# A change to a kernel

A Trainium2 kernel in raw Bass. Each change is traced through the code before it is run; then its result is given, and at the end why.

## The inputs

The reference program's inputs, by name, type and shape:

~~~text
x: float32 [8, 256, 256]
ctx_2048: float32 [8, 1601, 256]
g_xattn: float32 [2]
g_ffn: float32 [2]
L0_xattn_Wq: float32 [256, 256]
L0_xattn_bq: float32 [256]
L0_xattn_Wkv: float32 [256, 512]
L0_xattn_bkv: float32 [512]
L0_xattn_Wp: float32 [256, 256]
L0_xattn_bp: float32 [256]
L0_ffn_W_r: float32 [8, 256]
L0_ffn_b_r: float32 [8]
L0_ffn_W1: float32 [1024, 256]
L0_ffn_b1: float32 [1024]
L0_ffn_W2: float32 [256, 1024]
L0_ffn_b2: float32 [256]
L0_ffn_A1: float32 [8, 8, 256]
L0_ffn_B1: float32 [8, 1024, 8]
L0_ffn_A2: float32 [8, 8, 1024]
L0_ffn_B2: float32 [8, 256, 8]
L1_xattn_wq: float32 [256, 256]
L1_xattn_bq: float32 [256]
L1_xattn_wkv: float32 [512, 256]
L1_xattn_bkv: float32 [512]
L1_xattn_wp: float32 [256, 256]
L1_xattn_bp: float32 [256]
L1_ffn_gate_w: float32 [1024, 256]
L1_ffn_gate_b: float32 [1024]
L1_ffn_val_w: float32 [1024, 256]
L1_ffn_val_b: float32 [1024]
L1_ffn_out_w: float32 [256, 1024]
L1_ffn_out_b: float32 [256]
~~~

## The kernel

This version passes the check below. Parts that the changes do not touch are left out, as marked.

~~~python
from contextlib import ExitStack
import math
import concourse.bass as bass
from concourse import mybir
F32 = mybir.dt.float32
F16 = mybir.dt.float16
BF16 = mybir.dt.bfloat16
ALU = mybir.AluOpType
ACT = mybir.ActivationFunctionType
AX = mybir.AxisListType
RMAX = bass.bass_isa.ReduceOp.max
P = 128
BANK = 512
HEADS = 16
HD = 16
# ... lines 16 to 33 left out
class Shapes:
    def __init__(self, x_shape, ctx_shape):
        self.B, self.LQ, _ = x_shape
# ... lines 37 to 43 left out
        self.KT = 126
        self.KTILES = (self.NK + self.KT - 1) // self.KT
        self.NE = self.KTILES
        self.KLAST = self.NK - (self.KTILES - 1) * self.KT
        assert 0 < self.KLAST <= self.KT and self.KTILES % 2 == 0
# ... lines 49 to 55 left out
        self.VQ = (self.KTILES + 3) // 4
        self.KT1 = (self.LK + P - 1) // P
        self.K1LAST = self.LK - (self.KT1 - 1) * P
def along(ap, axis, n):
    shape = list(ap.shape)
    return ap.unsqueeze(axis).broadcast_to(shape[:axis] + [n] + shape[axis:])
def on_all_rows(vector):
    return vector.rearrange("(a n) -> a n", a=1).broadcast_to([P, vector.shape[0]])
class Kernel:
# ... lines 65 to 67 left out
    def link(self, eng, ins, sem):
        self.count[id(sem)] = self.count.get(id(sem), 0) + 1
        ins.then_inc(sem, 1)
        eng.wait_ge(sem, self.count[id(sem)])
    def sb(self, ctx, name, shape, dt=F32):
        return ctx.enter_context(self.nc.sbuf_tensor(name, shape, dt))
    def sem(self, ctx, name):
        handle = self.sems.enter_context(self.nc.semaphore(name))
        if self.sems is self.early:
            self.early_sems.append(handle)
        return handle
    def build(self):
        nc, sh = self.nc, self.sh
        with ExitStack() as lasting, ExitStack() as ctx:
# ... lines 82 to 86 left out
            self.onesf = self.sb(ctx, "onesf", [P, P])
# ... lines 88 to 105 left out
            self.d_v0 = dram("d_v0", [HEADS + 1, P, sh.VQ * P], F16)
# ... lines 107 to 156 left out
    def layernorm(self, ctx, tag, xn, extra_loads=None):
# ... lines 158 to 160 left out
            def _(sp):
                if extra_loads:
                    extra_loads(sp)
            @block.vector
            def _(v):
                self.norm_sums(v, nm)
                self.norm_apply(v, nm, xn)
            @block.scalar
            def _(a):
                self.norm_root(a, nm)
# ... lines 171 to 184 left out
            def _(pe):
                for b in range(banks):
                    if b >= 8:
                        pe.wait_ge(taken, before + b - 7)
                    for i in range(per):
                        c, t = jobs[per * b + i]
                        last = pe.transpose(bank(b)[:, i * P:(i + 1) * P], src[:, t, c * P:(c + 1) * P], ident[:, :])
                    last.then_inc(full, 1)
            @block.vector
            def _(v):
                for b in range(banks):
                    c, t = jobs[per * b]
                    v.wait_ge(full, before + b + 1)
                    v.tensor_copy(dst[:, c, t * P:(t + per) * P], bank(b)).then_inc(taken, 1)
                v.wait_ge(taken, before + banks)
# ... lines 200 to 209 left out
            def _(pe):
                for t in range(sh.NT):
                    for c in range(2):
                        ins = pe.matmul(self.PS[:, t // 2, (t % 2) * D:(t % 2 + 1) * D],
                                        srcT[:, c, t * P:(t + 1) * P], W[:, c, :],
                                        start=(c == 0), stop=(c == 1))
                self.link(pe, ins, self.pe)
    def tokens_psum(self):
        return self.PS[:, :, :].rearrange("p b (u d) -> p (b u) d", d=D)[:, 0:self.sh.NT, :]
    def first_queries_second_keys(self):
# ... lines 220 to 227 left out
        with ExitStack() as ctx:
# ... lines 229 to 257 left out
            zeroed, made, ones = self.sem(ctx, "zeroed"), self.sem(ctx, "id_made"), self.sem(ctx, "v1_ones")
# ... lines 259 to 337 left out
            def _(g):
                g.memset(pick[:, :], 0.0).then_inc(zeroed, 1)
                g.memset(self.idf[:, :], 0.0).then_inc(zeroed, 1)
                g.memset(self.idb[:, :], 0.0).then_inc(zeroed, 1)
                g.memset(self.onesf[:, :], 1.0).then_inc(zeroed, 1)
                g.wait_ge(zeroed, 4)
                for i in range(3):
                    g.memset(pick[32 * i:32 * i + 1, :], 1.0).then_inc(zeroed, 1)
                    g.wait_ge(zeroed, 5 + i)
# ... lines 347 to 368 left out
            def _(pe):
# ... lines 370 to 416 left out
                pe.wait_ge(zeroed, 7)
# ... lines 418 to 433 left out
            def _(a):
                def middle(j, m, k0, wd):
                    a.wait_ge(k_rest, j + 1)
                    a.activation(kp[:, m, 1, k0:k0 + wd], kt[:, j % 2, 0:wd], ACT.Copy).then_inc(k_mid, 1)
# ... lines 438 to 448 left out
                def value_tile(b, j, t):
# ... lines 450 to 455 left out
                    a.activation(vv[0:n, slot, t - t0, :, 0:HD], self.PS[0:n, 2 + j % 2, 0:D].rearrange("p (h d) -> p h d", d=HD),
                                 ACT.Copy).then_inc(v_taken, 1)
# ... lines 458 to 476 left out
            def _(v):
# ... lines 478 to 503 left out
                for r in range(NT // 2):
                    v.wait_ge(q_ps, r + 1)
                    v.tensor_tensor(xn[:, 2 * r:2 * r + 2, :], self.PS[:, Q_BANK + r % 4, :].rearrange("p (t d) -> p t d", d=D),
                                    along(bq[:, :], 1, 2), ALU.add).then_inc(q_taken, 1)
# ... lines 508 to 516 left out
                L(v.tensor_tensor(tg, qg, along(st[:, 1, :], 2, HD), ALU.mult))
                L(v.tensor_scalar(ig, tg, ROUND, ROUND, ALU.add, ALU.subtract))
                L(v.tensor_tensor(qg, ig, along(st[:, 0, :], 2, HD), ALU.mult))
# ... lines 520 to 527 left out
    def first_keys(self):
        nc, sh, w = self.nc, self.sh, self.w
        KT, NKT = sh.KT, sh.KTILES
        GT = 2
        NG = NKT // GT
        GW = GT * KT
        self.vctx = ExitStack()
        self.v_raw = self.sb(self.vctx, "v_raw", [P, NKT, D])
        self.v_top = self.sb(self.vctx, "v_top", [P, GT, D])
        with ExitStack() as ctx:
# ... lines 538 to 549 left out
            sk = self.sb(ctx, "k_scales", [P, HEADS, NKT])
# ... lines 551 to 565 left out
            stored = [self.sem(ctx, f"k_stored{i}") for i in range(2)]
            zeroed = self.sem(ctx, "k_zeroed")
# ... lines 568 to 570 left out
            def tiles(g):
                return [(j, min(KT, sh.NK - (g * GT + j) * KT)) for j in range(GT)]
            def spans(g):
                tl = tiles(g)
                return [(slice(0, GT), KT)] if all(n == KT for _, n in tl) else [(slice(j, j + 1), n) for j, n in tl]
            NDMA_OUT = 2 + 1
            @block.sync
            def _(sp):
# ... lines 579 to 587 left out
                def store(g):
                    n = keys(g)
                    sp.wait_ge(kT_ready, g + 1)
                    for c in range(2):
                        sp.dma_start(self.d_k0[:, 8 * c:8 * c + 8, :, g * GW:g * GW + n].rearrange("i h d n -> (h d) i n"),
                                     kT[:, g % 2, :, c, 0:n]).then_inc(stored[g % 2], 16)
                    sp.dma_start(self.d_inv[0:HEADS, :, g * GW:g * GW + n].rearrange("h d n -> (h d) n"),
                                 iT[:, g % 2, 0:n]).then_inc(stored[g % 2], 16)
# ... lines 596 to 605 left out
                sp.dma_start(self.d_sk[:, 0:HEADS, :], sk[:, :, :]).then_inc(stored[0], 16)
                for i in range(2):
                    sp.wait_ge(stored[i], 16 * (NDMA_OUT * ((NG + 1 - i) // 2) + (i == 0)))
            @block.tensor
            def _(pe):
                pe.wait_ge(ld_w, 32)
                pe.wait_ge(zeroed, 10)
                pe.wait_ge(bias_ready, 3)
                def turn(g):
# ... lines 615 to 618 left out
                    for i in range(4):
                        for c in range(2):
                            for j, n in tiles(g):
                                at = ((i % 2) * 2 + c) * GW + j * KT
                                pe.transpose(self.PS[:, 4 + i // 2, :].bitcast(BF16)[:, at:at + KT],
                                             parts[0:KT, g % 2, i, j, c * P:(c + 1) * P], self.idb[0:KT, 0:KT])
                    for j, n in tiles(g):
                        last = pe.transpose(self.PS[0:HEADS * IROWS, 6, :].bitcast(BF16)[:, j * KT:(j + 1) * KT],
                                            ip[0:KT, g % 2, j, :, :].rearrange("p h r -> p (h r)"), self.idb[0:KT, 0:KT])
                    last.then_inc(parts_T, 1)
                for g in range(NG):
# ... lines 630 to 633 left out
                    for y in range(2):
                        for j, n in tiles(g):
                            kv = self.PS[0:n, 2 * (g % 2) + y, j * D:(j + 1) * D]
                            for c in range(2):
                                pe.matmul(kv, cT[:, g % RC, c, j * KT:j * KT + n], W[:, c, y * D:(y + 1) * D],
# ... lines 639 to 646 left out
            def _(g):
                g.memset(pick[:, :], 0.0).then_inc(zeroed, 1)
                g.wait_ge(zeroed, 1)
                for i in range(3):
                    g.memset(pick[32 * i:32 * i + 1, :], 1.0).then_inc(zeroed, 1)
                    g.wait_ge(zeroed, 2 + i)
                g.memset(self.v_raw[:, NKT - 1, :], 0.0).then_inc(zeroed, 1)
                g.memset(self.v_top[:, :, :], 0.0).then_inc(zeroed, 1)
                g.memset(parts[:, :, :, :, :], 0.0).then_inc(zeroed, 1)
                g.memset(ip[:, :, :, :, :], 0.0).then_inc(zeroed, 1)
                g.memset(sk[:, :, :], 1.0).then_inc(zeroed, 1)
                g.memset(kf[:, :, :, :], 0.0).then_inc(zeroed, 1)
                g.wait_ge(zeroed, 10)
# ... lines 660 to 665 left out
                for i in range(NG):
# ... lines 667 to 670 left out
                    for s, n in spans(i):
# ... lines 672 to 674 left out
                        chained(g.tensor_copy(d[:, :, :, 4:6], along(d[:, :, :, 3], 3, 2)))
# ... lines 676 to 680 left out
            def _(v):
                by_head = lambda ap: ap.rearrange("p t (h d) -> p t h d", d=HD)
                v.wait_ge(zeroed, 10)
# ... lines 684 to 692 left out
                def scales(g):
# ... lines 694 to 697 left out
                    for s, n in spans(g):
# ... lines 699 to 706 left out
                        self.link(v, v.tensor_tensor(by_head(tmp[0:n, b, s, :]), by_head(ps), along(rc, 3, HD), ALU.mult), self.dv)
# ... lines 708 to 727 left out
                    v.wait_ge(cast, 2 * g + 2)
                    for s, n in spans(g):
                        self.link(v, v.tensor_tensor(parts[0:n, b, LO, s, :], tmp2[0:n, b, s, :], parts[0:n, b, MID, s, :], ALU.subtract), self.dv)
                    v.sem_inc(parts_ready, 1)
                def scaled(g):
                    b = g % 2
                    for s, n in spans(g):
                        sc = sk[0:n, :, g * GT + s.start:g * GT + s.stop].rearrange("p h t -> p t h")
                        self.link(v, v.tensor_tensor(by_head(kf[0:n, b, s, :]), by_head(parts[0:n, b, INT, s, :]), along(sc, 3, HD), ALU.mult), self.dv)
                    v.sem_inc(to_cast, 1)
                for g in range(NG):
                    scales(g)
                    if g >= 1:
                        rest(g - 1)
                    whole(g)
                    if g >= 1:
                        last(g - 1)
                    scaled(g)
                    largest(g)
                rest(NG - 1)
                last(NG - 1)
            @block.scalar
            def _(a):
                def high(g):
                    a.wait_ge(to_cast, 2 * g + 1)
                    a.activation(parts[0:KT, g % 2, HI, :, :], kf[0:KT, g % 2, :, :], ACT.Copy).then_inc(cast, 1)
                def middle(g):
                    a.wait_ge(to_cast, 2 * g + 2)
                    for s, n in spans(g):
                        ins = a.activation(parts[0:n, g % 2, MID, s, :], tmp2[0:n, g % 2, s, :], ACT.Copy)
                    ins.then_inc(cast, 1)
                def values(g):
                    a.wait_ge(kv_ready, g + 1)
                    if g >= 2:
                        a.wait_ge(kv_seen, g)
                    for s, n in spans(g):
                        ps = self.PS[0:n, 2 * (g % 2) + 1, :].rearrange("p (t d) -> p t d", d=D)[:, s, :]
                        a.activation(self.v_raw[0:n, g * GT + s.start:g * GT + s.stop, :], ps, ACT.Copy)
                        ins = a.activation(v_abs[0:n, g % 2, s, :], ps, ACT.Abs)
                    ins.then_inc(v_taken, 1)
                def evacuate(g):
                    a.wait_ge(parts_T, g + 1)
                    if g >= 2:
                        a.wait_ge(stored[g % 2], 16 * NDMA_OUT * (g // 2))
                    for i in range(2):
                        a.activation(kT[:, g % 2, 2 * i:2 * i + 2, :, :].rearrange("p i c n -> p (i c n)"),
                                     self.PS[:, 4 + i, :].bitcast(BF16)[:, 0:4 * GW], ACT.Copy).then_inc(self.ac, 1)
                    a.activation(iT[:, g % 2, :], self.PS[0:HEADS * IROWS, 6, :].bitcast(BF16)[:, 0:GW], ACT.Copy).then_inc(self.ac, 1)
                    self.count[id(self.ac)] += 3
                    a.wait_ge(self.ac, self.count[id(self.ac)])
                    a.sem_inc(kT_ready, 1)
                a.wait_ge(zeroed, 10)
                for g in range(NG):
                    if g >= 3:
                        evacuate(g - 3)
                    if g >= 1:
                        high(g - 1)
                    values(g)
                    if g >= 1:
                        middle(g - 1)
                evacuate(NG - 3)
                high(NG - 1)
                middle(NG - 1)
                evacuate(NG - 2)
                evacuate(NG - 1)
    def first_values(self):
        nc, sh = self.nc, self.sh
        NKT, KT, VQ = sh.KTILES, sh.KT, sh.VQ
        HB = HEADS // 4
        with self.vctx, ExitStack() as ctx:
            top = self.sb(ctx, "v_top_T", [P, 2])
            spread = self.sb(ctx, "v_spread", [P, 2, P])
            amx = self.sb(ctx, "v_amx", [P, D])
            rv = self.sb(ctx, "v_r", [P, D])
            vq = self.sb(ctx, "vq", [P, HEADS // 2, NKT, 2 * HD], F16)
            ones = self.sb(ctx, "v_ones", [P, 2], F16)
            cs = self.sb(ctx, "v_cs", [P, 4, HEADS * VQ])
            hl = self.sb(ctx, "v_hl", [P, 2, HEADS * VQ], F16)
            hlT = self.sb(ctx, "v_hlT", [P, 2, HB, P], F16)
            ident = self.sb(ctx, "v_ident", [P, P], F16)
            top_ready, top_turned = self.sem(ctx, "v_top_ready"), self.sem(ctx, "v_top_turned")
            spread_ready, all_max = self.sem(ctx, "v_spread_ready"), self.sem(ctx, "v_all_max")
            zeroed, scaled = self.sem(ctx, "vq_zeroed"), self.sem(ctx, "v_scaled")
            done, stored, sv_stored = self.sem(ctx, "vq_done"), self.sem(ctx, "vq_stored"), self.sem(ctx, "sv_stored")
            summed, sums_taken = self.sem(ctx, "v_summed"), self.sem(ctx, "v_sums_taken")
            turned, ready = self.sem(ctx, "v_sums_turned"), self.sem(ctx, "v_sums_ready")
            block = ctx.enter_context(nc.Block())
            sums = self.PS[:, 0, 0:HEADS * VQ]
            flat = vq[:, :, :, :].rearrange("p h t d -> p h (t d)")
            rows = HB * VQ
            @block.vector
            def _(v):
                L = lambda ins: self.link(v, ins, self.dv)
                L(v.tensor_tensor(self.v_top[:, 0, :], self.v_top[:, 0, :], self.v_top[:, 1, :], ALU.max))
                v.sem_inc(top_ready, 1)
                L(v.memset(cs[:, :, :], 0.0))
                v.wait_ge(top_turned, 1)
                L(v.tensor_reduce(top[:, :], self.PS[:, 2, 0:2 * P].rearrange("p (c k) -> p c k", c=2)[:, :, 0:KT], AX.X, ALU.max))
                for c in range(2):
                    L(v.tensor_scalar(spread[:, c, :], self.idf[:, :], top[:, c:c + 1], None, ALU.mult))
                v.sem_inc(spread_ready, 1)
                v.wait_ge(all_max, 1)
                L(v.tensor_scalar(amx[:, :], self.PS[:, 3, 0:D], 1.0 / 127.0, 1e-8, ALU.mult, ALU.max))
                v.sem_inc(scaled, 1)
                L(v.reciprocal(rv[:, :], amx[:, :]))
# ... lines 833 to 839 stand in the diff
                            v.wait_ge(summed, 1)
                        L(v.tensor_scalar(vq[0:KT, h, :, 0:HD], self.v_raw[0:KT, :, (8 * c + h) * HD:(8 * c + h + 1) * HD],
                                          ROUND, ROUND, ALU.add, ALU.subtract))
                        v.sem_inc(done, 1)
                L(v.tensor_copy(ident[:, :], self.idf[:, :]))
                v.wait_ge(summed, 2)
                last = NKT * 2 * HD - (VQ - 1) * P
                for g, n in (slice(0, VQ - 1), P), (slice(VQ - 1, VQ), last):
                    pick = lambda a: a.rearrange("p (h q) -> p h q", q=VQ)[0:n, :, g]
                    L(v.tensor_scalar(pick(cs[:, 0, :]), pick(sums), -1.0, None, ALU.mult))
                L(v.tensor_scalar(cs[:, 1, :], cs[:, 0, :], 1.0 / 16.0, None, ALU.mult))
                L(v.tensor_scalar(cs[:, 1, :], cs[:, 1, :], ROUND, ROUND, ALU.add, ALU.subtract))
                L(v.tensor_scalar(cs[:, 2, :], cs[:, 1, :], 16.0, None, ALU.mult))
                L(v.tensor_copy(hl[:, 0, :], cs[:, 2, :]))
                L(v.tensor_tensor(hl[:, 1, :], cs[:, 0, :], cs[:, 2, :], ALU.subtract))
                v.sem_inc(sums_taken, 1)
                v.wait_ge(turned, 1)
                L(v.tensor_copy(hlT[0:rows, :, :, :].rearrange("p x b n -> p (x b n)"), self.PS[0:rows, 1, :].bitcast(F16)))
# ... lines 858 to 868 stand in the diff
                ins.then_inc(top_turned, 1)
                pe.wait_ge(spread_ready, 1)
                pe.matmul(self.PS[:, 3, 0:D], self.onesf[:, :], spread[:, :, :].rearrange("p c k -> p (c k)"),
                          start=True, stop=True).then_inc(all_max, 1)
                for c in range(2):
                    for h in range(8):
                        pe.wait_ge(done, 8 * c + h + 1)
                        for q in range(VQ):
                            n = min(P, NKT * 2 * HD - q * P)
                            col = (8 * c + h) * VQ + q
                            ins = pe.matmul(self.PS[0:n, 0, col:col + 1], flat[0:KT, h, q * P:q * P + n], ones[0:KT, 0:1],
                                            start=True, stop=True)
                    ins.then_inc(summed, 1)
                pe.wait_ge(sums_taken, 1)
                for x in range(2):
                    for b in range(HB):
                        ins = pe.transpose(self.PS[0:rows, 1, :].bitcast(F16)[:, (x * HB + b) * P:(x * HB + b + 1) * P],
                                           hl[:, x, b * rows:(b + 1) * rows], ident[:, :])
                ins.then_inc(turned, 1)
# ... lines 888 to 893 stand in the diff
                    for h in range(8):
                        sp.wait_ge(done, 8 * c + h + 1)
                        sp.dma_start(self.d_v0[8 * c + h, 0:KT, 0:W], flat[0:KT, h, :]).then_inc(stored, 16)
# ... lines 897 to 907 stand in the diff
        nc, sh = self.nc, self.sh
        NE, NM, NC, KT, QC, QT, PIECES = sh.NE, sh.NM, sh.NC, sh.KT, sh.QC, sh.QT, sh.PIECES
        IB = 2 * NC
        LOOPS = HEADS // 2
        RE = 8
        LAG = 4
        AHEAD = 20
        TURN = NE - 4
        SPLIT = NE - 9
        QW = QC // 4
        V_DMAS = 4
        assert IB == 4 and (IB * NE) % RE == 0 and NE % 2 == 0 and (RE - LAG) >= 2
        LN255 = math.log(255.0)
        K_DMAS, Q_DMAS, O_DMAS = 9, 6, 8
        with ExitStack() as ctx:
            PAD = sh.KTILES * KT + P - KT - sh.NK
            Kb = self.sb(ctx, "a_K", [M_ROWS.stop, 2, sh.NK + PAD], BF16)
            Qb = self.sb(ctx, "a_Q", [M_ROWS.stop, 4, QC], BF16)
            Vb = self.sb(ctx, "a_V", [P, 2, sh.KTILES, 2 * HD], F16)
            skb = self.sb(ctx, "a_sk", [P, 2, sh.KTILES])
            sqb = self.sb(ctx, "a_sq", [P, 2, sh.NT])
            e = self.sb(ctx, "a_e", [KT, RE, QC])
            p = self.sb(ctx, "a_p", [P, RE, QC], F16)
            sel = self.sb(ctx, "a_sel", [P, 2 * HD])
            mx = self.sb(ctx, "a_mx", [P, QT * (sh.WHOLE + 1)])
            ms = self.sb(ctx, "a_ms", [P, 4, QT])
            mparts = self.sb(ctx, "a_mparts", [P, QT, P], BF16)
            og = self.sb(ctx, "a_og", [P, 2, QW])
            init = self.sem(ctx, "a_init")
            ld_k = [self.sem(ctx, f"k_loaded{b}") for b in range(2)]
            ld_v = [self.sem(ctx, f"v_loaded{b}") for b in range(2)]
            ld_q = [self.sem(ctx, f"q_loaded{b}") for b in range(4)]
            FIRST = 5
            ld_first, FIRST_LOADED = self.part_loaded, [16 * (self.ctx_loads[i] + 3) for i in range(FIRST)]
            spare = self.sem(ctx, "spare_head_written")
            scores_e, exp_done = self.sem(ctx, "scores_e"), self.sem(ctx, "exp_done")
            rounded = self.sem(ctx, "rounded")
            av_done, scores_m, max_done = (self.sem(ctx, n) for n in ("av_done", "scores_m", "max_done"))
            m_ready, m_split, m_turned, m_rows = (self.sem(ctx, n) for n in ("m_ready", "m_split", "m_turned", "m_rows"))
            gathered, o_stored = self.sem(ctx, "o_gathered"), [self.sem(ctx, f"o_stored{i}") for i in range(2)]
            chain = self.sem(ctx, "m_chain")
            sp_held, pool_held = self.sem(ctx, "sp_held"), self.sem(ctx, "pool_held")
            block = ctx.enter_context(nc.Block())
            LINKS = 5
            def e_bank(i, s):
                return 2 * ((i + s + (s > TURN)) % 2)
            def t_bank(i):
                return 2 * ((i + TURN + 1) % 2)
            O_BANK, M_BANK = 4, 5
            def key_rows(t):
                return sh.KLAST if t == sh.KTILES - 1 else KT
            stream = [("m", 1, j) for j in range(AHEAD, NM)] + [("m", 2, j) for j in range(AHEAD)]
            order, owed = [], []
            at = 0
            for slot in range(2 * NE):
                s, y = divmod(slot, 2)
                order.append(("e", s, y))
                if (s, y) == (TURN, 1):
                    order.append(("turn",))
                while at * 2 * NE < (slot + 1) * len(stream):
                    order.append(stream[at])
                    at += 1
                if y == 1:
                    if s < LAG:
                        owed.append(("av", -1, NE - LAG + s))
                    owed += [("av", 0, t) for t in range(NE) if max(t + LAG, LAG + 2 + t // 2) == s]
                order += owed
                owed = []
            assert at == len(stream)
            assert order.index(("m", 1, NM - 1)) < order.index(("e", TURN - 2, 0))
            @block.gpsimd
            def _(g):
                for s in self.early_sems:
                    g.sem_clear(s)
                g.memset(mparts[:, :, :], 0.0).then_inc(init, 1)
                g.memset(sel[:, 0:HD], 0.0).then_inc(init, 1)
                g.memset(sel[:, HD:2 * HD], 1.0).then_inc(init, 1)
                g.wait_ge(init, 3)
                g.memset(p[96:P, :, :], SHIFT).then_inc(init, 1)
                g.memset(Kb[0:E_ROWS, :, sh.NK:sh.NK + PAD], 0.0).then_inc(init, 1)
# ... lines 988 to 991 left out
                def split(it, ii, first=False):
# ... lines 993 to 1004 left out
                    g.tensor_copy(hi, along(ms[:, 2, :], 2, 3)).then_inc(chain, 1)
# ... lines 1006 to 1008 left out
                    g.tensor_copy(mid, along(ms[:, 3, :], 2, 2)).then_inc(chain, 1)
# ... lines 1010 to 1036 left out
            def load_v(sp, h, b, at):
                r = slice(at * P // V_DMAS, (at + 1) * P // V_DMAS)
                sp.dma_start(Vb[r, b, :, :].rearrange("p t d -> p (t d)"), self.d_v0[h, r, 0:sh.KTILES * 2 * HD]).then_inc(ld_v[b], 16)
# ... lines 1040 to 1123 left out
            def _(pe):
                def e_half(g, i, s, y, first_body):
# ... lines 1126 to 1133 left out
                    last = pe.matmul(self.PS[:, e_bank(i, s) + y, :], Kb[0:E_ROWS, (i // NC) % 2, s * KT:s * KT + P],
# ... lines 1135 to 1204 left out
            def _(a):
                def gather(n, b, o_used):
# ... lines 1207 to 1209 left out
                    a.activation(og[:, b, :], self.PS[:, O_BANK, 0:QW], ACT.Copy).then_inc(gathered, 1)
                def rows(n, b, bank):
                    a.wait_ge(m_turned, n + 1)
                    a.activation(Qb[M_AT:M_AT + IROWS, b, :], self.PS[M_AT:M_AT + IROWS, bank, :].bitcast(BF16),
                                 ACT.Copy).then_inc(m_rows, 1)
                def body(g, i, first_body):
                    n = g * IB + i
                    hb = i // NC
                    for s in range(NE):
# ... lines 1219 to 1225 left out
                        a.activation(e[0:r, kk % RE, :], self.PS[0:r, e_bank(i, s):e_bank(i, s) + 2, :], ACT.Exp,
                                     scale=skb[0:r, hb, s:s + 1]).then_inc(exp_done, 1)
# ... lines 1228 to 1279 left out
    def project(self, layer):
# ... lines 1281 to 1283 left out
        with ExitStack() as ctx:
# ... lines 1285 to 1312 left out
            if layer == 0:
                rx = self.sb(ctx, "pr_rows", [P, 2, NT, P])
                spread = self.sem(ctx, "pr_spread")
                with nc.Block() as block:
                    @block.scalar
                    def _(a):
                        a.wait_ge(r_ready, 1)
                        for c in range(2):
                            a.activation(rx[:, c, :, :].rearrange("p t (h d) -> p t h d", d=HD), along(r[:, :, 8 * c:8 * c + 8], 3, HD),
                                         ACT.Copy).then_inc(spread, 1)
                    @block.sync
                    def _(sp):
                        load(sp)
                        sp.wait_ge(ld_w, 48)
                    @block.tensor
                    def _(pe):
                        turn_sums(pe)
                        for c in range(2):
                            pe.wait_ge(spread, c + 1)
                            for t in range(NT):
                                ins = pe.transpose(self.PS[:, 4 * c + t // 4, (t % 4) * P:(t % 4 + 1) * P],
                                                   rx[:, c, t, :], self.idf[:, :])
                            ins.then_inc(turned, 1)
                    @block.vector
                    def _(v):
                        reciprocals(v)
                        v.wait_ge(ld_w, 48)
                        v.wait_ge(ld_o, 32)
                        for c in range(2):
                            v.wait_ge(turned, c + 1)
                            self.link(v, v.scalar_tensor_tensor(out=o[:, c, :], in0=o[:, c, :], scalar=sv[:, c:c + 1],
                                                                in1=self.PS[:, 4 * c:4 * c + 4, :].rearrange("p b n -> p (b n)"),
                                                                op0=ALU.mult, op1=ALU.mult), self.dv)
                with nc.Block() as block:
                    @block.tensor
                    def _(pe):
                        for t in range(NT):
                            for c in range(2):
                                ins = pe.matmul(self.PS[:, t // 2, (t % 2) * D:(t % 2 + 1) * D], o[:, c, t * P:(t + 1) * P], W[:, c, :],
                                                start=(c == 0), stop=(c == 1))
                            if t % 2 == 1:
                                ins.then_inc(full, 1)
                    @block.vector
                    def _(v):
                        for b in range(NT // 2):
                            y, xs = yt[:, b % 2], self.x[:, 2 * b:2 * b + 2, :]
                            v.wait_ge(full, b + 1)
                            self.link(v, v.tensor_tensor(y, self.PS[:, b, :].rearrange("p (t d) -> p t d", d=D), along(bp[:, :], 1, 2),
                                                         ALU.add), self.dv)
                            self.link(v, v.scalar_tensor_tensor(out=xs, in0=y, scalar=self.gates[:, layer:layer + 1], in1=xs,
                                                                op0=ALU.mult, op1=ALU.add), self.dv)
# ... lines 1364 to 1372 left out
            with nc.Block() as block:
                @block.sync
                def _(sp):
                    load(sp)
                    sp.wait_ge(ld_w, 32)
                @block.tensor
                def _(pe):
                    turn_sums(pe)
                    self.turn_int_weight(pe, wi, sw, 1, 2)
                    pe.wait_ge(ld_o, 32)
                    pe.wait_ge(r_ready, 1)
                    pe.wait_ge(self.weight_taken, self.weights)
                    for b in range(NT // 2):
                        for t in (2 * b, 2 * b + 1):
                            for c in range(2):
                                ins = pe.transpose(self.PS[:, b, (t % 2) * D + c * P:(t % 2) * D + (c + 1) * P], o[:, c, t * P:(t + 1) * P],
                                                   self.idf[:, :])
                        ins.then_inc(turned, 1)
                @block.vector
                def _(v):
                    v.wait_ge(ld_w, 32)
                    self.int_weight(v, W, wi, wT, sw, st, self.gates[:, layer:layer + 1], 1, 2)
                    self.link(v, v.tensor_scalar(bp[:, :], bp[:, :], self.gates[:, layer:layer + 1], None, ALU.mult), self.dv)
                    self.link(v, v.tensor_tensor(self.x[:, :, :], self.x[:, :, :], along(bp[:, :], 1, NT), ALU.add), self.dv)
                    reciprocals(v)
                    for b in range(NT // 2):
                        v.wait_ge(turned, b + 1)
                        by_head = lambda ap: ap.rearrange("p t (h d) -> p t h d", d=HD)
                        ts = slice(2 * b, 2 * b + 2)
                        self.link(v, v.tensor_tensor(by_head(ot[:, ts, :]), by_head(self.PS[:, b, :].rearrange("p (t d) -> p t d", d=D)),
                                                     along(r[:, ts, :], 3, HD), ALU.mult), self.dv)
                    self.int_rows(v, ot, oi, sx[:, 0, :], sx[:, 1, :])
            self.transpose_rows("_po", oi, oT, BF16)
            with nc.Block() as block:
                @block.tensor
                def _(pe):
                    for t in range(NT):
                        for c in range(2):
                            ins = pe.matmul(self.PS[:, t // 2, (t % 2) * D:(t % 2 + 1) * D], oT[:, c, t * P:(t + 1) * P], wT[:, c, :],
                                            start=(c == 0), stop=(c == 1))
                        if t % 2 == 1:
                            ins.then_inc(full, 1)
                @block.vector
                def _(v):
                    for b in range(NT // 2):
                        y = yt[:, b % 2]
                        v.wait_ge(full, b + 1)
                        self.link(v, v.tensor_tensor(y, self.PS[:, b, :].rearrange("p (t d) -> p t d", d=D), along(sw[:, :], 1, 2),
                                                     ALU.mult), self.dv)
                        for i in range(2):
                            t = 2 * b + i
                            self.link(v, v.scalar_tensor_tensor(out=self.x[:, t, :], in0=y[:, i, :], scalar=sx[:, 0, t:t + 1],
                                                                in1=self.x[:, t, :], op0=ALU.mult, op1=ALU.add), self.dv)
    def int_rows(self, v, src, dst, scale, recip):
        self.link(v, v.tensor_reduce(scale, src[:, :, :], AX.X, ALU.max, apply_absolute_value=True), self.dv)
        self.link(v, v.tensor_scalar(scale, scale, 1.0 / 127.0, 1e-8, ALU.mult, ALU.max), self.dv)
        self.link(v, v.reciprocal(recip, scale), self.dv)
        self.link(v, v.tensor_tensor(src[:, :, :], src[:, :, :], along(recip, 2, D), ALU.mult), self.dv)
# ... lines 1431 to 1441 left out
    def turn_int_weight(self, pe, ints, rows, b0, b1):
# ... lines 1443 to 1447 left out
        pe.matmul(self.PS[:, b1, 0:D], self.onesf[:, :], self.w_spread[:, :, :].rearrange("p c k -> p (c k)"),
                  start=True, stop=True).then_inc(self.weight_turned, 1)
    def qdq_rows(self, v, src, dst, scale, recip, n):
        self.link(v, v.tensor_reduce(scale, src, AX.X, ALU.max, apply_absolute_value=True), self.dv)
        self.link(v, v.tensor_scalar(scale, scale, 1.0 / 127.0, 1e-8, ALU.mult, ALU.max), self.dv)
        self.link(v, v.reciprocal(recip, scale), self.dv)
        self.link(v, v.tensor_tensor(dst, src, along(recip, 2, D), ALU.mult), self.dv)
        self.link(v, v.tensor_scalar(dst, dst, ROUND, ROUND, ALU.add, ALU.subtract), self.dv)
        self.link(v, v.tensor_tensor(dst, dst, along(scale, 2, D), ALU.mult), self.dv)
# ... lines 1457 to 1462 left out
            def _(pe):
                for c in range(2):
                    for t in range(2):
                        last = pe.transpose(self.PS[:, 0, (2 * c + t) * P:(2 * c + t + 1) * P], src[:, t, c * P:(c + 1) * P], self.idf[:, :])
                last.then_inc(full, 1)
            @block.vector
            def _(v):
                v.wait_ge(full, 1)
                self.link(v, v.tensor_copy(dst[:, :, :].rearrange("p c o -> p (c o)"), self.PS[:, 0, :]), self.dv)
    def moe(self):
# ... lines 1473 to 1478 left out
        with ExitStack() as ctx:
# ... lines 1480 to 1493 left out
            with ExitStack() as c1:
# ... lines 1495 to 1554 left out
                def _(g):
                    for i in range(EXPERTS):
                        g.memset(ranks[:, i:i + 1], float(EXPERTS - i)).then_inc(ranked, 1)
                    g.memset(part[:, :], 1.0 / (2 * RANK)).then_inc(ranked, 1)
                @block.scalar
                def _(a):
                    a.wait_ge(shifted, 1)
                    a.activation(pr[:, :, :], pr[:, :, :], ACT.Exp).then_inc(exped, 1)
                    a.wait_ge(turned, 1)
                    for i in range(2):
                        a.activation(zT[:, i * 2 * CH:(i + 1) * 2 * CH], self.PS[:, 4 + 2 * i:6 + 2 * i, :].rearrange("p b n -> p (b n)"),
                                     ACT.Copy).then_inc(z_taken, 1)
                    for c in range(NCH):
                        a.wait_ge(w_ready, c + 1)
                        a.activation(wb[:, :, c * CH:(c + 1) * CH], self.PS[:, 2 * c:2 * c + 2, :], ACT.Copy)
                @block.vector
                def _(v):
                    L = lambda ins: self.link(v, ins, self.dv)
                    e3 = lambda a: along(a, 2, EXPERTS)
                    t3 = lambda a: along(a, 1, NT)
# ... lines 1575 to 1594 left out
                    for k in range(2):
                        L(v.tensor_scalar(mask[k].rearrange("p t (e r) -> p t e r", r=RANK), along(oh[:, k, :, :], 3, RANK),
# ... lines 1597 to 1600 left out
                    for k in range(2):
                        L(v.tensor_tensor(mask[k], mask[k], along(wk[:, k, :], 2, ER), ALU.mult))
# ... lines 1603 to 1670 left out
                def _(a):
                    def gelu(c, f, k):
                        m = c * NF + f
                        a.wait_ge(h_ready[k], m + 1)
                        a.activation(hT[:, c % 2, k, f, :], self.PS[:, m % 3, :], ACT.Gelu_apprx_tanh,
                                     bias=b1[:, f:f + 1]).then_inc(h_done[k], 1)
                    for c in range(NCH):
                        if c >= 2:
                            a.wait_ge(u_ready, c - 1)
                            a.wait_ge(hc_ready, (c - 1) * NF)
                        for f in range(NF):
                            gelu(c, f, 0)
                            if f >= 1:
                                gelu(c, f - 1, 1)
                        gelu(c, NF - 1, 1)
# ... lines 1686 to 1712 left out
    def second_queries(self):
        nc, sh, w = self.nc, self.sh, self.w
        NT = sh.NT
        with ExitStack() as ctx:
# ... lines 1717 to 1734 left out
                def _(v):
                    self.qdq_rows(v, xn[:, :, :], tmp[:, :, :], st[:, 0, :], st[:, 1, :], NT)
                    self.qdq_rows(v, W[:, :, :], Wd[:, :, :], st2[:, 0:2], st2[:, 2:4], 2)
# ... lines 1738 to 1740 left out
            with nc.Block() as block:
                @block.vector
                def _(v):
                    q = xn[:, :, :]
                    self.link(v, v.tensor_tensor(q, self.tokens_psum(), along(bq[:, :], 1, NT), ALU.add), self.dv)
                    self.link(v, v.tensor_scalar(q, q, 0.25, None, ALU.mult), self.dv)
                    self.split3(v, q, parts[:, 0], parts[:, 1], parts[:, 2], tmp[:, :, :])
            stored = self.sem(ctx, "q1_stored")
            for i in range(3):
                self.transpose_rows(f"_q1{i}", parts[:, i], pT, BF16)
                with nc.Block() as block:
                    @block.sync
                    def _(sp):
                        for c in range(2):
                            for b in range(sh.B):
                                sp.dma_start(self.d_q1[i, b, 8 * c:8 * c + 8].rearrange("h d n -> (h d) n"),
                                             pT[:, c, b * sh.LQ:(b + 1) * sh.LQ]).then_inc(stored, 16)
                            sp.dma_start(self.d_q1[i, sh.B, 8 * c:8 * c + 8].rearrange("h d n -> (h d) n"),
                                         pT[:, c, 0:sh.LQ]).then_inc(stored, 16)
                        sp.wait_ge(stored, 32 * (sh.B + 1) * (i + 1))
    def second_attention(self):
# ... lines 1762 to 1765 left out
        NE = KT1
# ... lines 1767 to 1775 left out
        QT = LQ // P
# ... lines 1777 to 1788 left out
        NM = len(pieces)
# ... lines 1790 to 1806 left out
        with ExitStack() as ctx:
# ... lines 1808 to 1849 left out
            def _(sp):
# ... lines 1851 to 1855 left out
                def stored(g, i):
# ... lines 1857 to 1859 left out
                def body(g, i, first_body):
# ... lines 1861 to 1870 left out
                    if i > 0:
                        stored(g, i - 1)
                    elif not first_body:
                        stored(g - 1, IB - 1)
# ... lines 1875 to 1880 left out
                stored(LOOPS - 1, IB - 1)
# ... lines 1882 to 1962 left out
            def _(a):
                def gather(n, b, stores):
# ... lines 1965 to 1967 left out
                    a.activation(og[:, b, :], self.PS[:, O_BANK, 0:LQ], ACT.Copy).then_inc(gathered, 1)
                def rows(n, slot, bank):
                    a.wait_ge(m_turned, n + 1)
                    a.activation(Qb[ROWS:ROWS + MROWS, slot, :], self.PS[ROWS:ROWS + MROWS, bank, :].bitcast(BF16),
                                 ACT.Copy).then_inc(m_rows, 1)
# ... lines 1973 to 2067 left out
    def gated_ffn(self):
# ... lines 2069 to 2071 left out
        with ExitStack() as ctx:
# ... lines 2073 to 2095 left out
            with nc.Block() as block:
                @block.sync
                def _(sp):
                    for i, name in enumerate(srcs):
                        cc = w[name].shape[0] // P
                        sp.dma_start(wf[:, i, :].rearrange("p (c n) -> p c n", c=cc), w[name].rearrange("(c p) n -> p c n", p=P)).then_inc(ld[i], 16)
                    for dst, src in ((gb, "L1_ffn_gate_b"), (vb, "L1_ffn_val_b"), (ob, "L1_ffn_out_b")):
                        sp.dma_start(dst[:, :], on_all_rows(w[src])).then_inc(ld_b, 16)
                    sp.wait_ge(ld_b, 48)
                @block.tensor
                def _(pe):
                    for i in range(3):
                        pe.wait_ge(part, i + 1)
                        pe.matmul(self.PS[:, i, 0:2], self.onesf[:, :], gw[:, i, 0:2], start=True, stop=True).then_inc(summed, 1)
                @block.vector
                def _(v):
# ... lines 2112 to 2127 left out
                    L(v.tensor_tensor(xn[:, :, :], xn[:, :, :], along(st[:, 1, :], 2, D), ALU.mult))
# ... lines 2129 to 2132 left out
                def _(a):
                    self.norm_root(a, nm)
                    a.wait_ge(rounder, 1)
                    for i in range(3):
                        a.wait_ge(scale_ready, i + 1)
                        a.activation(wf[:, i, :], wf[:, i, :], ACT.Identity, bias=rnd[:, 0:1], scale=gw[:, i, 3:4]).then_inc(shifted, 1)
                @block.gpsimd
                def _(g):
                    g.memset(rnd[:, :], ROUND).then_inc(rounder, 1)
                    for i in range(3):
                        g.wait_ge(shifted, i + 1)
                        g.tensor_scalar(wf[:, i, :], wf[:, i, :], ROUND, -1.0, ALU.subtract, ALU.max).then_inc(clipped, 1)
                        g.wait_ge(clipped, 2 * i + 1)
                        g.tensor_scalar(tern[i][:, :], wf[:, i, :], 1.0, None, ALU.min).then_inc(clipped, 1)
                    g.wait_ge(clipped, 6)
# ... lines 2148 to 2150 left out
            with ExitStack() as c2:
                gv_ps, g_taken, v_taken, g_ready, g_act = (self.sem(c2, n) for n in ("gv_ps", "g_taken", "v_taken", "g_ready", "g_act"))
                h_ready, h_turned, hT_ready, o_ps, o_taken = (self.sem(c2, n) for n in ("hq_ready", "hq_turned", "hqT_ready", "fo_ps", "fo_taken"))
                stored = self.sem(c2, "out_stored")
# ... lines 2155 to 2193 left out
                def _(a):
                    def front(t):
                        a.wait_ge(gv_ps, t + 1)
                        if t >= 2:
                            a.wait_ge(h_ready, t - 1)
                        a.activation(vt[:, t % 2, :], self.PS[:, 2:4, :].rearrange("p b n -> p (b n)"), ACT.Copy,
                                     scale=st[:, 2, t:t + 1]).then_inc(v_taken, 1)
                        a.wait_ge(g_ready, t + 1)
                        a.activation(gt[:, t % 2, :], gt[:, t % 2, :], ACT.Silu).then_inc(g_act, 1)
                    front(0)
                    for t in range(NT):
                        if t + 1 < NT:
                            front(t + 1)
                        a.wait_ge(h_turned, t + 1)
                        if t >= 2:
                            a.wait_ge(o_ps, t - 1)
                        a.activation(hT[:, t % 2, :], self.PS[:, 4, :].bitcast(BF16), ACT.Copy).then_inc(hT_ready, 1)
                @block.gpsimd
                def _(g):
                    for t in range(NT):
                        g.wait_ge(v_taken, t + 1)
                        g.tensor_tensor(vt[:, t % 2, :], vt[:, t % 2, :], vb[:, :], ALU.add).then_inc(v_ready, 1)
# ... lines 2216 to 2256 left out
                def _(sp):
                    for t in range(NT):
                        sp.wait_ge(o_ready, t + 1)
                        sp.dma_start(out_v[:, t, :], self.x[:, t, :]).then_inc(stored, 16)
                    sp.wait_ge(stored, 16 * NT)
# ... lines 2262 to 2299 left out
~~~

## The check

Each version is built for the chip and then run in the instruction-level simulator with its race detector on. The run must end, and the outputs must be finite and agree with the reference within bounds. A version can fail by a data race, a semaphore race, a deadlock, NaN or inf, wrong values, a read of memory that it has not written, or a refusal by the build. The simulator fills memory that was never written with NaN and refuses most reads of bytes that still belong to an earlier tile.

## Change 1, to the kernel above

~~~diff
--- before.py
+++ after.py
@@ -833,7 +833,6 @@
                 for c in range(2):
                     w = slice(c * P, (c + 1) * P)
                     L(v.tensor_tensor(self.v_raw[0:KT, :, w], self.v_raw[0:KT, :, w], along(rv[0:KT, w], 1, NKT), ALU.mult))
-                    v.wait_ge(zeroed, 2)
                     for h in range(8):
                         if c == 1:
                             v.wait_ge(stored, 16 * 9)
@@ -858,11 +857,21 @@
                 v.sem_inc(ready, 1)
             @block.gpsimd
             def _(g):
-                g.memset(vq[:, :, :, :], 0.0).then_inc(zeroed, 1)
                 g.memset(ones[:, :], 1.0).then_inc(zeroed, 1)
-                g.wait_ge(zeroed, 2)
+                g.wait_ge(zeroed, 1)
+            def store_corrections(eng, x):
+                for h in range(HEADS + 1):
+                    b, r = (h // HB, (h % HB) * VQ) if h < HEADS else (0, 0)
+                    eng.dma_start(self.d_v0[h, KT + x, :].rearrange("(q n) -> q n", n=P), hlT[r:r + VQ, x, b, :]).then_inc(stored, 16)
+            @block.scalar
+            def _(a):
+                a.activation(vq[:, :, :, HD:2 * HD].rearrange("p h t d -> p (h t) d"), along(self.onesf[:, 0:HD], 1, HEADS // 2 * NKT),
+                             ACT.Copy, scale=0.0).then_inc(zeroed, 1)
+                a.wait_ge(ready, 1)
+                store_corrections(a, 1)
             @block.tensor
             def _(pe):
+                pe.wait_ge(zeroed, 2)
                 pe.wait_ge(top_ready, 1)
                 for c in range(2):
                     ins = pe.transpose(self.PS[:, 2, c * P:(c + 1) * P], self.v_top[:, 0, c * P:(c + 1) * P], self.idf[:, :])
@@ -888,6 +897,7 @@
             @block.sync
             def _(sp):
                 W = NKT * 2 * HD
+                sp.wait_ge(zeroed, 2)
                 sp.wait_ge(scaled, 1)
                 sp.dma_start(self.d_sv.rearrange("(a n) -> a n", a=1), amx[0:1, :]).then_inc(sv_stored, 16)
                 for c in range(2):
@@ -897,11 +907,7 @@
                         if c == 0 and h == 0:
                             sp.dma_start(self.d_v0[HEADS, 0:KT, 0:W], flat[0:KT, 0, :]).then_inc(stored, 16)
                 sp.wait_ge(ready, 1)
-                for x in range(2):
-                    for h in range(HEADS + 1):
-                        b, r = (h // HB, (h % HB) * VQ) if h < HEADS else (0, 0)
-                        sp.dma_start(self.d_v0[h, KT + x, :].rearrange("(q n) -> q n", n=P),
-                                     hlT[r:r + VQ, x, b, :]).then_inc(stored, 16)
+                store_corrections(sp, 0)
                 sp.wait_ge(stored, 16 * (17 + 2 * (HEADS + 1)))
                 sp.wait_ge(sv_stored, 16)
     def first_attention(self):
~~~

### Trace

1. Hunks, in order.
 - Hunk 1 removes `v.wait_ge(zeroed, 2)` before the vector engine's writes to `vq`.
 - Hunk 2a drops the Pool memset of `vq`. Pool keeps the `ones` memset, and its wait becomes `g.wait_ge(zeroed, 1)`.
 - Hunk 2b adds `store_corrections`, which uses `hlT`, `d_v0` rows 126 and 127, and `stored`.
 - Hunk 2c adds a scalar block. It writes `vq[..., HD:2*HD]` from `self.onesf` with scale 0.0, increments `zeroed`, waits for `ready` and stores x = 1.
 - Hunk 2d adds `pe.wait_ge(zeroed, 2)`.
 - Hunk 3 adds `sp.wait_ge(zeroed, 2)`.
 - Hunk 4 leaves x = 0 on sync. The final wait is unchanged.

2. Who writes each byte of `vq` that is read? The tile is [128, 8, NKT, 32] in F16. The vector engine writes `vq[0:KT, h, :, 0:HD]`, which is columns 0..15 of each 32, partitions 0..125. Scalar writes columns 16..31 on all 128 partitions and all 8 h. The readers are `flat[0:KT, h, q * P:q * P + n]` on PE and `flat[0:KT, h, :]` in the DMAs. Both stop at partition 126. Partitions 126 and 127 of columns 0..15 are now never written, but no printed line reads them. No NaN comes from here.

3. Is the scalar operand well formed? The output is `"p h t d -> p (h t) d"` of a slice with t step 32 and h step 32*NKT, so h and t merge into one dimension of 8*NKT, giving [128, 8*NKT, 16]. The input is `along(self.onesf[:, 0:HD], 1, HEADS // 2 * NKT)`. `//` and `*` associate left, so that is 8*NKT, and the shape is [128, 8*NKT, 16] with a zero step. Both operands are in SBUF. Scale is an immediate, and 1.0 * 0.0 = 0.0, which is the value the memset gave. `self.onesf` was written by `g.memset(self.onesf[:, :], 1.0)` in an earlier block, and Pool waited `zeroed` to 4 there. The source is finite.

4. Does removing the vector wait leave two unordered writes to one address? Vector writes halves 0..15 and scalar writes halves 16..31 of each 32-element group. The byte ranges are disjoint at 32-byte runs. In the second pass (c = 1) vector rewrites columns 0..15 only, after `v.wait_ge(summed, 1)` and `v.wait_ge(stored, 16 * 9)`. The zero columns stay zero. Disjoint bytes close this.

5. Are the readers ordered behind scalar's zeros and Pool's ones? PE starts with `pe.wait_ge(zeroed, 2)`. Exactly two increments exist, one from Pool on `ones` and one from scalar on `vq`, so 2 means both completed. Sync has the same wait before its first DMA. For head 0 PE also waits `done` 1, and for head 15 `done` 16. RAW is covered for both writers.

6. Does `stored` stay unambiguous now that two queues increment it? Sync's first trips are h = 0, then the spare head, then h = 1..7. That is 9 DMAs, or 144, before c = 1. The vector wait at 144 stands before `done` 9, which sync needs to issue a tenth. Scalar's DMAs stand behind `a.wait_ge(ready, 1)`, which vector raises only at its end. So only those nine DMAs can fill 144. The total is 17 + 17 + 17 = 51 DMAs, 816, and sync waits 16 * (17 + 34) = 816. A wait for the full total has one meaning, whatever the order of completions. The Trainium skill's page on DMA warns about an intermediate wait filled by a later DMA; neither of these waits is of that kind.

7. Are the corrections ordered and in bounds? `ready` follows the linked copy into `hlT`, so both issuers read completed bytes. x = 0 writes row 126 and x = 1 writes row 127 of `d_v0[h]`, for h = 0..16. The body rows are 0:126, so there is no overlap. For h = 15, b = 3 and r = 3*VQ, inside the 4*VQ rows copied. A plain DMA from the scalar queue is allowed (HWDGE). Sync's 816 covers scalar's 17 DMAs before the block ends.

8. Is there a cycle? Scalar's activation and Pool's memset wait for nothing, so `zeroed` reaches 2. PE then waits `top_ready`, which vector raises without waiting for PE. Vector waits `top_turned`, `all_max`, `summed`, `sums_taken` and `turned` partners in the old order. Sync waits `zeroed` and `scaled`. None of the new waits depends on its own engine's later work, so the block runs to its end.

9. What does `g.wait_ge(zeroed, 1)` mean now? In the old text both increments came from Pool and the wait was for 2, their total. Now there are two increments:
 - Pool: `g.memset(ones[:, :], 1.0).then_inc(zeroed, 1)`
 - Scalar: `a.activation(vq..., scale=0.0).then_inc(zeroed, 1)`

 Nothing orders them: scalar's instruction has no wait before it, and Pool's has none either. Schedule one: Pool's memset of [128, 2] ends first, `zeroed` = 1, and the wait passes on Pool's own increment. Schedule two: scalar's activation ends first, `zeroed` = 1, and the wait passes while the memset of `ones` may be in flight. The wait stands for one of two, an intermediate value with increments from two engines. That is a wait that different increments can meet.

10. Does any other line rescue it? No earlier wait in the Pool block or in scalar's block pins the order. Nothing follows the wait on Pool, so no data depends on it, and values are unharmed because PE uses the full 2. The ambiguity itself remains, and it lies in the program's order graph rather than in a particular timing. By contrast, the waits of PE and sync at 2 equal the total and are sound.

11. Remaining places: space shrinks nowhere and grows nowhere. PSUM accesses are untouched; banks 0 to 3 keep their waits. `store_corrections` is defined before both uses.

12. Weighing: data order, values, shapes and counts all close. The one finding is the Pool wait for 1 on `zeroed`, shared by the unordered increments of Pool and scalar. It carries no data, so only a detector that judges waits by the increments able to meet them would stop the run, and the check includes semaphore races. The forecast is a semaphore race at that wait; failing that, the version would pass.

Verdict before the run: it fails with a semaphore race (chance of passing: 35 in 100).

### Result

The version failed with a semaphore race.

~~~text
SemaphoreRace: Pool (I-8118) waits for semaphore $170 vq_zeroed >= 1, which can be met by Pool (I-7587) (incremented it to 1) and also by Activation (I-7591) (incremented it to 2): on hardware the wait may pass after either.
~~~

## Trying a fix

Step 9 found it. Pool's I-8118 is `g.wait_ge(zeroed, 1)` on `$170 vq_zeroed`; I-7587 is Pool's `ones` memset, I-7591 Activation's write of `vq`. A repair must count both or separate them. Waiting for 2, the total PE and sync already use, suffices.

~~~diff
--- before.py
+++ after.py
@@ -859,5 +859,5 @@
             def _(g):
                 g.memset(ones[:, :], 1.0).then_inc(zeroed, 1)
-                g.wait_ge(zeroed, 1)
+                g.wait_ge(zeroed, 2)
             def store_corrections(eng, x):
                 for h in range(HEADS + 1):
~~~

Only two increments of `zeroed` exist, so a wait for 2 counts both and neither can be left uncounted. Activation's write waits for nothing, so Pool cannot deadlock. The sum on `stored` stays 51 DMAs, and its wait for 144 precedes `ready`. The remaining risk is a fault the first one hid, such as the interleaved writes of Activation and Vector to `vq`, whose bytes are disjoint. Chance of passing: 88 in 100.

The patched version passed the check.

The run confirms that the count of 2 removes the race and that no further fault shows in the simulator; the patched version was not run on a chip. The patch cures the fault and keeps the change whole. Pool now also waits for Activation's write, but nothing follows in its block. "A repair must count both or separate them" is too strict: deleting the Pool wait, on which no data depends, would also remove the ambiguity.

## Why change 1 failed

The deciding rule comes from the message: a wait that either of two increments can meet "may pass after either". An increment that a wait does not count is safe when ordered after the wait, or after the increments that the wait counted; here neither holds. Before the change both increments were Pool's own and the wait asked for their total.

Only the checker objects: PE and sync waited for the full total before reading. No run on a chip is shown (not run).

The trace in hindsight. The forecast was right, and for the reported cause; steps 9 and 10 decided it. Step 8 has a slip: it says "Vector waits `top_turned`, `all_max`, `summed`, `sums_taken` and `turned` partners", but vector raises `sums_taken` with `v.sem_inc(sums_taken, 1)`, and the tensor block waits for it. The freedom from a cycle still holds. Recounted, 9 DMAs give 144 and 51 give 816. The result settles step 12's open doubt: the checker does reject a wait that no data depends on. The patched version keeps the halved `vq` writes and the split stores, which supports steps 2 to 7 in the simulator.

To carry over. When one of several increments of a semaphore moves to another engine, recheck every wait on it, even one with nothing after it: a wait below the total is ambiguous if an increment that it does not count can meet it in place of one that it counts, and is ordered neither after the wait nor after the increments that it counts. The wait for 144 on `stored` is also below its total and now has increments from two queues, yet it is sound, because every DMA beyond the first nine is ordered after it.
